# A change to a kernel

A Trainium2 kernel in raw Bass. Each change is traced through the code before it is run; then its result is given, and at the end why.

## The inputs

From the reference program:

~~~python
kernel_name = 'mk_conv_preact_d2_conv_nchw128_c6f1c3'
~~~

The reference program's inputs, by name, type and shape:

~~~text
x: float32 [104, 128, 16, 16]
L0_conv_w_in: float32 [384, 128]
L0_conv_b_in: float32 [384]
L0_conv_w_out: float32 [128, 128]
L0_conv_b_out: float32 [128]
L1_conv_w_down: float32 [128, 128, 9]
L1_conv_w_up: float32 [128, 128, 9]
L1_conv_w_right: float32 [128, 128, 9]
L1_conv_w_left: float32 [128, 128, 9]
~~~

## The kernel

This version passes the check below.

~~~python
from contextlib import ExitStack
import numpy as np
import concourse.bass as bass
from concourse import mybir
F32 = mybir.dt.float32
F32R = mybir.dt.float32r
ACT = mybir.ActivationFunctionType
ALU = mybir.AluOpType
AX = mybir.AxisListType
IMAGES, C, SIDE = 104, 128, 16
L = SIDE * SIDE
T = 26
B = IMAGES // T
HEADS = 4
DH = C // HEADS
SCALE = float(DH) ** -0.5
GROUP = C // 32
TAPS = 9
STEPS = SIDE - 1
QT = L // 128
UNITS = HEADS * QT
PARTS = 3 * DH
ROWS = PARTS + 2
W_Q, W_K, W_V, W_O, AVG, IDENT, BIAS = 0, 128, 256, 384, 512, 640, 768
B_Q, B_K, B_V, B_O = BIAS, BIAS + 1, BIAS + 2, BIAS + 3
SMALL = BIAS + 4
def neighbours():
    angles = [(0, 90), (0, -90)]
    for i in range(1, 4):
        angles += [(45 * j, -90 + 45 * i) for j in range(8)]
    angles = np.array(angles)
    d = np.abs(angles.reshape(T, 1, 2) - angles.reshape(1, T, 2))
    d = np.sum(np.minimum(d, 360 - d), axis=2)
    near = d == 45
    near[0, -8::2] = True
    near[-8::2, 0] = True
    near[1, 2:10:2] = True
    near[2:10:2, 1] = True
    return [[int(j) for j in np.argwhere(near[i]).reshape(-1)] for i in range(T)]
NEAR = neighbours()
def column(j, rings=(1, 2, 3)):
    return [2 + 8 * (i - 1) + j for i in rings]
ORDER = (column(1) + column(2, (2, 1, 3)) + column(0) + column(3) + column(7) + [0, 1]
         + column(4) + column(6, (1, 3, 2)) + column(5))
PREP = (column(1) + column(2, (2,)) + column(0, (2,)) + column(2, (1, 3)) + column(0, (1, 3)) + column(3)
        + [0, 1] + column(7) + column(4) + column(6) + column(5))
LEAD = 14
KEYS = [NEAR[m] for m in ORDER]
UNIT0 = [2 * sum(len(n) for n in KEYS[:p]) for p in range(T + 1)]
ALL_UNITS = UNIT0[T]
PAIRS = ALL_UNITS // 2
NEEDS = [max(PREP.index(m) for m in KEYS[p]) for p in range(T)]
LAST_USE = [max(p for p in range(T) if m in KEYS[p]) for m in range(T)]
assert sorted(ORDER) == sorted(PREP) == list(range(T))
for _j, _m in enumerate(PREP):
    assert LAST_USE[_m] < T + _j - LEAD
    assert _j - LEAD + 2 <= min(_p for _p in range(T) if _m in KEYS[_p]) - 2
PLACE = (list(range(4)) * T)[:20] + [0, 1, 2, 0, 1, 2]
PLACE_USES = [PLACE.count(k) for k in range(4)]
P_RING, S_RING = 4, 2
TILE = 4
def place_before(p):
    return max(q for q in range(-T, p) if PLACE[q % T] == PLACE[p])
def live(b, t):
    return not isinstance(b, int) or 0 <= b * T + t < IMAGES
def prepared(b, i):
    b, j = (b + 1, i - (T - LEAD)) if i >= T - LEAD else (b, i + LEAD)
    return (b, j) if not isinstance(b, int) or 0 <= b < B else None
def need(engine, semaphore, b, per_sample, count):
    if not isinstance(b, int):
        engine.wait_ge(semaphore, b * per_sample + count)
    elif b * per_sample + count > 0:
        engine.wait_ge(semaphore, b * per_sample + count)
def walk(engine, body):
    body(-1, range(8 * (T - LEAD - 1), 8 * T))
    body(0, range(8 * T))
    with engine.Fori(1, B - 1) as b:
        body(b, range(8 * T))
    body(B - 1, range(8 * T))
    body(B, range(20))
def build(nc, x, small, w_sweep, out):
    y_dram = nc.dram_tensor("y_after_attention", (IMAGES, C, L), F32, kind="Internal").ap()
    parts_dram = nc.dram_tensor("parts_of_k_and_q", (T, 4, C, L), F32, kind="Internal").ap()
    x_b = x.rearrange("(b t) c l -> b t c l", t=T)
    y_b = y_dram.rearrange("(b t) c l -> b t c l", t=T)
    x_all = x.rearrange("i c l -> c i l")
    y_all = y_dram.rearrange("i c l -> c i l")
    out_all = out.rearrange("i c l -> c i l")
    ctx = ExitStack()
    attention = ExitStack()
    with ctx:
        def sem(name):
            return ctx.enter_context(nc.semaphore(name))
        def sb(stack, name, shape, dt=F32):
            return stack.enter_context(nc.sbuf_tensor(name, shape, dt))
        cst = sb(ctx, "cst", [128, SMALL])
        stats = sb(ctx, "stats", [128, IMAGES, 6])
        work = sb(ctx, "work", [128, 5, IMAGES])
        norm = sb(ctx, "norm", [128, 2, IMAGES])
        out_bias = sb(ctx, "out_bias", [128, 1])
        ones = sb(ctx, "ones", [128, DH])
        kstack = sb(attention, "kstack", [128, T, HEADS, L], F32R)
        v = sb(attention, "v", [128, T, QT * C])
        probs = sb(attention, "probs", [128, P_RING, HEADS * L])
        sums = sb(attention, "sums", [128, S_RING, HEADS * L])
        qstack = sb(attention, "qstack", [128, 4, HEADS, L], F32R)
        x_k = sb(attention, "x_k", [128, 2, L])
        g = sb(attention, "g", [128, 2, L])
        kq = sb(attention, "kq", [128, 2, 2, L])
        parts = sb(attention, "parts", [128, 2, 4, L], F32R)
        x_t = sb(attention, "x_t", [128, 2, L])
        row_max = sb(attention, "row_max", [128, 2, UNITS, 2])
        neg_max = sb(attention, "neg_max", [128, UNITS])
        max_parts = sb(attention, "max_parts", [128, 2, 2 * UNITS], F32R)
        max_rows = sb(attention, "max_rows", [2 * UNITS, 2, 128], F32R)
        recip = sb(attention, "recip", [128, L])
        attn = sb(attention, "attn", [128, 2, L])
        y_t = sb(attention, "y_t", [128, 2, L])
        norm_b = sb(attention, "norm_b", [128, 2, T])
        attention.close()
        PI = 2 * T
        xs = [sb(ctx, f"xs{p}", [128, PI, SIDE, SIDE]) for p in range(2)]
        w_raw = sb(ctx, "w_raw", [128, 2, TAPS * C])
        w_hi = sb(ctx, "w_hi", [128, 4, TAPS * C], F32R)
        w_lo = sb(ctx, "w_lo", [128, 4, TAPS * C], F32R)
        row_hi = sb(ctx, "row_hi", [128, 2, SIDE * T], F32R)
        row_lo = sb(ctx, "row_lo", [128, 2, SIDE * T], F32R)
        y_back = sb(ctx, "y_back", [128, 2, 4 * L])
        ps_t = [ctx.enter_context(nc.psum_tensor(f"ps_t{i}", [128, 512], F32)) for i in range(3)]
        ps_m = [ctx.enter_context(nc.psum_tensor(f"ps_m{i}", [128, 512], F32)) for i in range(2)]
        ps_o = [ctx.enter_context(nc.psum_tensor(f"ps_o{i}", [128, 512], F32)) for i in range(2)]
        ps_x = ctx.enter_context(nc.psum_tensor("ps_x", [128, 512], F32))
        s_small = sem("small_loaded")
        s_const = sem("constants_set")
        s_pre = [sem(f"statistics_x_loaded{i}") for i in range(P_RING)]
        s_read = sem("statistics_x_read")
        s_link = sem("dve_step")
        s_mean = sem("channel_means_made")
        s_var = sem("channel_variances_made")
        s_veps = sem("group_variance_plus_eps_made")
        s_ob = sem("value_bias_projected")
        s_ob2 = sem("output_bias_made")
        s_avg = sem("group_average_made")
        s_rt = sem("square_root_made")
        s_norm = sem("norm_tables_made")
        s_normb = sem("norm_of_sample_ready")
        s_xk = [sem(f"x_to_prepare_loaded{i}") for i in range(2)]
        s_g = sem("g_made")
        s_kq = sem("k_and_q_projected")
        s_kqc = sem("k_and_q_copied")
        s_hi_p = sem("hi_parts_made")
        s_lo_p = sem("lo_parts_made")
        s_vp = sem("v_projected")
        s_v = sem("v_copied")
        s_wr = [sem(f"parts_written{i}") for i in range(2)]
        s_ks = [sem(f"keys_stacked{i}") for i in range(2)]
        s_xt = [sem(f"x_to_add_loaded{i}") for i in range(2)]
        s_qs = [sem(f"query_stacked{i}") for i in range(4)]
        s_ms = [sem(f"row_scores_made{i}") for i in range(2)]
        s_mr = [sem(f"row_max_made{i}") for i in range(2)]
        s_neg = sem("negative_max_made")
        s_mhi = sem("max_hi_made")
        s_mp = sem("max_parts_made")
        s_mt = sem("max_transposed")
        s_mc = sem("max_rows_copied")
        s_mk = [sem(f"max_stacked{i}") for i in range(2)]
        s_t = sem("scores_made")
        s_e = sem("exp_made")
        s_pv = sem("values_product_made")
        s_ps = sem("pair_summed")
        s_d = sem("row_sums_made")
        s_rc = sem("row_sums_inverted")
        s_n = sem("attention_divided")
        s_op = sem("output_projected")
        s_y = sem("y_made")
        s_st = sem("y_stats_made")
        s_ys = [sem(f"y_stored{i}") for i in range(2)]
        s_w = [sem(f"sweep_w_loaded{i}") for i in range(2)]
        s_whi = sem("sweep_w_hi_made")
        s_wsp = sem("sweep_w_split")
        s_yl = [sem(f"first_pair_y_loaded{i}") for i in range(2 * T // 4)]
        s_yl2 = sem("second_pair_y_loaded")
        s_xn = [sem(f"pair_normalised{i}") for i in range(2)]
        s_cv = [sem(f"conv_made{i}") for i in range(2)]
        s_new = [sem(f"new_row_made{i}") for i in range(2)]
        s_hi = [sem(f"row_hi_made{i}") for i in range(2)]
        s_lo = [sem(f"row_lo_made{i}") for i in range(2)]
        s_yb = [sem(f"y_reloaded{i}") for i in range(2)]
        s_yp = sem("pair_b_y_reloaded")
        s_fa = sem("first_pair_added")
        s_fb = sem("second_pair_added")
        s_out = sem("out_stored")
        HALF = T // 2
        FIRST_TILES = -(-T // TILE)
        TILES = IMAGES // TILE
        PG = PI // 4
        FINAL_SPLITS = 62
        FILL = 8 * (T - LEAD)
        def fill_tiles(b, s):
            if not isinstance(b, int) or b != -1 or s < FILL:
                return range(0)
            at = FIRST_TILES + 2 * (s - FILL) // 8
            return range(at, at + 1) if (s - FILL) % 4 == 0 and at < TILES else range(0)
        def filled(b, s):
            return isinstance(b, int) and b == -1 and s == 8 * T - 1
        block = ctx.enter_context(nc.Block())
        FIRST, REST, ALL = slice(0, T), slice(T, IMAGES), slice(0, IMAGES)
        def scores_until(p):
            return UNIT0[p % T + 1] + p // T * ALL_UNITS
        def store(queue, pair, k, added):
            queue.wait_ge(added, k + 1)
            queue.dma_start(out_all[:, pair * PI + 4 * k:pair * PI + 4 * k + 4, :],
                            xs[pair][:, 4 * k:4 * k + 4, :, :].rearrange("c i h w -> c i (h w)")
                            ).then_inc(s_out, 16)
        def parts_of(row, c):
            return row[:, c, :].rearrange("c (p i) -> c p i", i=T)
        def place(d, j):
            return j if d % 2 == 0 else j * -1 + STEPS
        def line(xp, c, d, at):
            one = xp[:, c * T:c * T + T, bass.ds(at, 1), :] if d < 2 else xp[:, c * T:c * T + T, :, bass.ds(at, 1)]
            return one.rearrange("c i a w -> c (a w) i") if d < 2 else one.rearrange("c i h a -> c (h a) i")
        @block.sync
        def _(sp):
            sp.dma_start(cst[:, :], small).then_inc(s_small, 16)
            def load_tile(n):
                if n >= P_RING:
                    sp.wait_ge(s_read, n - P_RING + 1)
                sp.dma_start(probs[:, n % P_RING, :].rearrange("c (i l) -> c i l", l=L),
                             x_all[:, TILE * n:TILE * n + TILE, :]).then_inc(s_pre[n % P_RING], 16)
            for n in range(FIRST_TILES):
                load_tile(n)
            def body(b, slots):
                for s in slots:
                    i, r = divmod(s, 8)
                    for n in fill_tiles(b, s):
                        load_tile(n)
                    if r == 0:
                        nxt = prepared(b, i + 1) if i + 1 < T else prepared(b + 1, 0)
                        if nxt:
                            bp, j = nxt
                            sp.dma_start(x_k[:, j % 2, :], x_b[bp][PREP[j], :, :]).then_inc(s_xk[j % 2], 16)
                        if live(b, i - 1):
                            db, p = divmod(i - 1, T)
                            if not prepared(b, i - 1):
                                need(sp, s_y, b + db, T, p - 1)
                            sp.dma_start(x_t[:, p % 2, :], x_b[b + db][ORDER[p], :, :]).then_inc(s_xt[p % 2], 16)
                    if r == 6 and prepared(b, i):
                        bp, j = prepared(b, i)
                        need(sp, s_lo_p, bp, T, j + 1)
                        sp.dma_start(parts_dram[PREP[j]].rearrange("k c l -> c k l"),
                                     parts[:, j % 2, :, :].bitcast(F32)).then_inc(s_wr[j % 2], 16)
                    before = prepared(b, i - 1)
                    if r == 7 and before:
                        bp, j = before
                        m = PREP[j]
                        need(sp, s_wr[j % 2], bp, 16 * HALF, 16 * (j // 2 + 1))
                        if not prepared(b, i):
                            need(sp, s_ks[j % 2], bp, 48 * HALF, 48 * (j // 2))
                        for row, part in enumerate((0, 1, 0)):
                            sp.dma_start(kstack[DH * row:DH * row + DH, m, :, :].bitcast(F32),
                                         parts_dram[m, part].rearrange("(h d) l -> d h l", d=DH)
                                         ).then_inc(s_ks[j % 2], 16)
                    if r == 5 and live(b, i + 3):
                        db, p = divmod(i + 3, T)
                        need(sp, s_t, b + db, 2 * ALL_UNITS, 2 * scores_until(place_before(p)))
                        for row, part in enumerate((2, 2, 3)):
                            sp.dma_start(qstack[DH * row:DH * row + DH, PLACE[p], :, :].bitcast(F32),
                                         parts_dram[ORDER[p], part].rearrange("(h d) l -> d h l", d=DH)
                                         ).then_inc(s_qs[PLACE[p]], 16)
            walk(sp, body)
            sp.wait_ge(s_st, IMAGES)
            for i in range(2):
                sp.wait_ge(s_ys[i], 16 * B * HALF)
            for d in range(2):
                sp.dma_start(w_raw[:, d, :], w_sweep[:, d, :]).then_inc(s_w[d], 16)
            for k in range(PG):
                sp.dma_start(xs[0][:, 4 * k:4 * k + 4, :, :].rearrange("c i h w -> c i (h w)"),
                             y_all[:, 4 * k:4 * k + 4, :]).then_inc(s_yl[k], 16)
            for d in range(2, 4):
                sp.wait_ge(s_wsp, d - 1)
                sp.dma_start(w_raw[:, d - 2, :], w_sweep[:, d, :]).then_inc(s_w[d - 2], 16)
            for k in range(PG):
                sp.dma_start(xs[1][:, 4 * k:4 * k + 4, :, :].rearrange("c i h w -> c i (h w)"),
                             y_all[:, PI + 4 * k:PI + 4 * k + 4, :]).then_inc(s_yl2, 16)
            for k in range(PG):
                if k >= 2:
                    sp.wait_ge(s_fa, k - 1)
                sp.dma_start(y_back[:, k % 2, :].rearrange("c (i l) -> c i l", l=L),
                             y_all[:, 4 * k:4 * k + 4, :]).then_inc(s_yb[k % 2], 16)
                if k >= 1:
                    store(sp, 0, k - 1, s_fa)
            store(sp, 0, PG - 1, s_fa)
            sp.wait_ge(s_out, 16 * PG)
            sp.dma_start(xs[0][:, :, :, :].rearrange("c i h w -> c i (h w)"),
                         y_all[:, PI:2 * PI, :]).then_inc(s_yp, 16)
            for k in range(PG):
                store(sp, 1, k, s_fb)
            sp.wait_ge(s_out, 16 * 2 * PG)
        @block.gpsimd
        def _(pool):
            pool.memset(ones[:, :], 1.0).then_inc(s_const, 1)
            pool.wait_ge(s_const, 1)
            pool.memset(kstack[PARTS:ROWS, :, :, :].bitcast(F32), 1.0).then_inc(s_const, 1)
            def body(b, slots):
                for s in slots:
                    i, r = divmod(s, 8)
                    if r == 5 and prepared(b, i):
                        bp, j = prepared(b, i)
                        need(pool, s_hi_p, bp, T, j + 1)
                        both = parts[:, j % 2, :, :].rearrange("c (a k) l -> c a k l", k=2)
                        nc.gpsimd.tensor_tensor(both[:, :, 1, :], kq[:, j % 2, :, :], both[:, :, 0, :].bitcast(F32),
                                                ALU.subtract).then_inc(s_lo_p, 1)
                    q, u = divmod(s - 2, 8)
                    if u % 2 == 0 and live(b, q) and u // 2 < len(KEYS[q % T]):
                        db, p = divmod(q, T)
                        n = UNIT0[p] // 2 + u // 2
                        need(pool, s_e, b + db, 2 * ALL_UNITS, 4 * n + 4)
                        need(pool, s_d, b + db, PAIRS, n - S_RING + 1)
                        nc.gpsimd.tensor_tensor(sums[:, n % S_RING, :], probs[:, 2 * n % P_RING, :],
                                                probs[:, (2 * n + 1) % P_RING, :], ALU.add).then_inc(s_ps, 1)
            walk(pool, body)
            pool.wait_ge(s_norm, 3)
            pool.wait_ge(s_yl2, 16 * PG)
            for i in range(PI):
                last = nc.gpsimd.tensor_scalar(xs[1][:, i, :, :], xs[1][:, i, :, :],
                                               norm[:, 0, PI + i:PI + i + 1], norm[:, 1, PI + i:PI + i + 1],
                                               ALU.mult, ALU.add)
            last.then_inc(s_xn[1], 1)
            for c in range(2):
                pool.wait_ge(s_lo[c], FINAL_SPLITS)
            for k in range(PG):
                pool.wait_ge(s_yb[k % 2], 16 * (k // 2 + 1))
                part = xs[0][:, 4 * k:4 * k + 4, :, :].rearrange("c i h w -> c (i h w)")
                nc.gpsimd.tensor_tensor(part, part, y_back[:, k % 2, :], ALU.add).then_inc(s_fa, 1)
        @block.scalar
        def _(act):
            def square_root(which, images):
                act.wait_ge(s_veps, which + 1)
                nc.scalar.activation(work[:, 3, images], work[:, 2, images], ACT.Sqrt).then_inc(s_rt, 1)
            square_root(0, FIRST)
            def body(b, slots):
                for s in slots:
                    i, r = divmod(s, 8)
                    if r == 4 and live(b, i + 1):
                        db, p = divmod(i + 1, T)
                        need(act, s_mc, b + db, T, p + 1)
                        for part in range(2):
                            act.dma_start(
                                qstack[PARTS + part:PARTS + part + 1, PLACE[p], :, :].bitcast(F32)
                                .rearrange("p h (k l) -> p (h k) l", l=128),
                                max_rows[UNITS * part:UNITS * part + UNITS, p % 2, :].bitcast(F32)
                            ).then_inc(s_mk[p % 2], 16)
                    if r == 4 and prepared(b, i):
                        bp, j = prepared(b, i)
                        need(act, s_kq, bp, T, j + 1)
                        need(act, s_lo_p, bp, T, j - 1)
                        for k, bias in enumerate((B_K, B_Q)):
                            nc.scalar.activation(kq[:, j % 2, k, :], ps_x[:, L * k:L * k + L], ACT.Identity,
                                                 bias=cst[:, bias:bias + 1]).then_inc(s_kqc, 1)
                        need(act, s_wr[j % 2], bp, 16 * HALF, 16 * (j // 2))
                        need(act, s_kqc, bp, 2 * T, 2 * j + 2)
                        both = parts[:, j % 2, :, :].rearrange("c (a k) l -> c a k l", k=2)
                        nc.scalar.activation(both[:, :, 0, :], kq[:, j % 2, :, :], ACT.Copy).then_inc(s_hi_p, 1)
                    if live(b, i) and i < T and r < 2 * len(KEYS[i]):
                        n = UNIT0[i] + r
                        for half in range(2):
                            need(act, s_t, b, 2 * ALL_UNITS, 2 * n + half + 1)
                            if half == 0:
                                need(act, s_pv, b, ALL_UNITS, n - P_RING + 1)
                                need(act, s_ps, b, PAIRS, (n - P_RING) // 2 + 1)
                            nc.scalar.activation(probs[:, n % P_RING, 512 * half:512 * half + 512],
                                                 ps_t[(2 * n + half) % 3][:, :], ACT.Exp,
                                                 scale=SCALE).then_inc(s_e, 1)
                    if r == 5 and prepared(b, i):
                        bp, j = prepared(b, i)
                        need(act, s_vp, bp, T, j + 1)
                        need(act, s_pv, bp - 1, ALL_UNITS, UNIT0[LAST_USE[PREP[j]] + 1])
                        nc.scalar.activation(v[:, PREP[j], :], ps_x[:, 0:QT * C], ACT.Copy).then_inc(s_v, 1)
                    if r == 2 and live(b, i - 2):
                        db, p = divmod(i - 2, T)
                        need(act, s_y, b + db, T, p + 1)
                        act.dma_start(y_b[b + db][ORDER[p], :, :], y_t[:, p % 2, :]).then_inc(s_ys[p % 2], 16)
                    if filled(b, s):
                        square_root(1, REST)
            walk(act, body)
            square_root(2, ALL)
            for pair in range(2):
                done, splits = 4 * STEPS * pair, FINAL_SPLITS * pair
                for d in range(4):
                    if d % 2 == 0:
                        if d == 0:
                            act.wait_ge(s_xn[pair], 1)
                        for c in range(2):
                            if splits:
                                act.wait_ge(s_lo[c], splits)
                            nc.scalar.activation(parts_of(row_hi, c), line(xs[pair], c, d, 0),
                                                 ACT.Copy).then_inc(s_hi[c], 1)
                        splits += 1
                    with act.Fori(1, STEPS + 1) as j:
                        for c in range(2):
                            act.wait_ge(s_new[c], j + done)
                            nc.scalar.activation(parts_of(row_hi, c), line(xs[pair], c, d, place(d, j)),
                                                 ACT.Copy).then_inc(s_hi[c], 1)
                    done += STEPS
                    splits += STEPS
        @block.vector
        def _(dve):
            vec = nc.vector
            links = [0]
            def link(ins):
                links[0] += 1
                ins.then_inc(s_link, 1)
                dve.wait_ge(s_link, links[0])
            def norm_tables(which, images):
                mean, var, t2, root, scratch = (work[:, i, images] for i in range(5))
                stat = [stats[:, images, k] for k in range(6)]
                scale, bias = norm[:, 0, images], norm[:, 1, images]
                link(vec.tensor_tensor(t2, stat[1], stat[4], ALU.subtract))
                link(vec.tensor_scalar(scratch, t2, 0.5, None, ALU.mult))
                link(vec.tensor_tensor(t2, scratch, scratch, ALU.mult))
                link(vec.tensor_tensor(var, stat[2], stat[5], ALU.add))
                link(vec.scalar_tensor_tensor(var, var, 1.0 / L, t2, ALU.mult, ALU.add))
                link(vec.tensor_tensor(scratch, stat[1], stat[4], ALU.add))
                vec.tensor_scalar(mean, scratch, 0.5, None, ALU.mult).then_inc(s_mean, 1)
                dve.wait_ge(s_avg, 2 * which + 1)
                link(vec.tensor_tensor(t2, mean, ps_x[:, images], ALU.subtract))
                link(vec.tensor_tensor(scratch, t2, t2, ALU.mult))
                link(vec.tensor_scalar(bias, ps_x[:, images], -1.0, None, ALU.mult))
                vec.tensor_tensor(var, scratch, var, ALU.add).then_inc(s_var, 1)
                dve.wait_ge(s_avg, 2 * which + 2)
                vec.tensor_scalar(t2, ps_x[:, slice(images.start + 128, images.stop + 128)], 1e-5, None,
                                  ALU.add).then_inc(s_veps, 1)
                dve.wait_ge(s_rt, which + 1)
                link(vec.reciprocal(scale, root))
                link(vec.tensor_tensor(scratch, scale, scale, ALU.mult))
                link(vec.tensor_tensor(scratch, scratch, t2, ALU.mult))
                link(vec.tensor_scalar(scratch, scratch, -0.5, 1.5, ALU.mult, ALU.add))
                link(vec.tensor_tensor(scale, scale, scratch, ALU.mult))
                vec.tensor_tensor(bias, bias, scale, ALU.mult).then_inc(s_norm, 1)
                dve.wait_ge(s_norm, which + 1)
            def read_tile(n):
                dve.wait_ge(s_pre[n % P_RING], 16 * (n // P_RING + 1))
                for k in range(TILE):
                    last = vec.bn_stats(stats[:, TILE * n + k, :], probs[:, n % P_RING, L * k:L * k + L])
                last.then_inc(s_read, 1)
            for n in range(FIRST_TILES):
                read_tile(n)
            dve.wait_ge(s_read, FIRST_TILES)
            dve.wait_ge(s_small, 16)
            dve.wait_ge(s_ob, 1)
            vec.tensor_scalar(out_bias[:, :], ps_x[:, 256:257], cst[:, B_O:B_O + 1], None, ALU.add).then_inc(s_ob2, 1)
            norm_tables(0, FIRST)
            def body(b, slots):
                def row_maxima(p, db, w):
                    for half in range(2):
                        n = len(KEYS[p][2 * half:2 * half + 2])
                        need(dve, s_ms[half], b + db, T * UNITS, UNITS * p + w + 1)
                        vec.tensor_reduce(row_max[:, p % 2, w, half:half + 1], ps_m[half][:, 0:n * L],
                                          AX.X, ALU.max).then_inc(s_mr[half], 1)
                def invert(p, db, piece):
                    part = slice(L // 4 * piece, L // 4 * piece + L // 4)
                    if piece == 0:
                        need(dve, s_d, b + db, PAIRS, UNIT0[p + 1] // 2)
                        need(dve, s_n, b + db, T, p)
                    vec.reciprocal(recip[:, part], ps_o[p % 2][:, L + part.start:L + part.stop]).then_inc(s_rc, 1)
                for s in slots:
                    i, r = divmod(s, 8)
                    prep = prepared(b, i)
                    for n in fill_tiles(b, s - 12):
                        read_tile(n)
                    if r == 3 and live(b, i + 1):
                        db, p = divmod(i + 1, T)
                        need(dve, s_mt, b + db, T, p + 1)
                        need(dve, s_mk[p % 2], b + db, 32 * HALF, 32 * (p // 2))
                        vec.tensor_copy(max_rows[:, p % 2, :], ps_x[0:2 * UNITS, 0:128]).then_inc(s_mc, 1)
                    q, w = divmod(s + 14, 8)
                    if live(b, q):
                        db, p = divmod(q, T)
                        row_maxima(p, db, w)
                        if w == UNITS - 1:
                            for half in range(2):
                                need(dve, s_mr[half], b + db, T * UNITS, UNITS * (p + 1))
                            vec.tensor_reduce(neg_max[:, :], row_max[:, p % 2, :, :], AX.X, ALU.max,
                                              negate=True).then_inc(s_neg, 1)
                            need(dve, s_mt, b + db, T, p - 1)
                            need(dve, s_neg, b + db, T, p + 1)
                            vec.tensor_copy(max_parts[:, p % 2, 0:UNITS], neg_max[:, :]).then_inc(s_mhi, 1)
                            need(dve, s_mhi, b + db, T, p + 1)
                            vec.tensor_tensor(max_parts[:, p % 2, UNITS:2 * UNITS], neg_max[:, :],
                                              max_parts[:, p % 2, 0:UNITS].bitcast(F32),
                                              ALU.subtract).then_inc(s_mp, 1)
                    if r == 1 and live(b, i - 2):
                        db, p = divmod(i - 2, T)
                        need(dve, s_op, b + db, T, p + 1)
                        need(dve, s_xt[p % 2], b + db, 16 * HALF, 16 * (p // 2 + 1))
                        need(dve, s_ys[p % 2], b + db, 16 * HALF, 16 * (p // 2))
                        vec.scalar_tensor_tensor(y_t[:, p % 2, :], ps_x[:, 0:L], out_bias[:, 0:1],
                                                 x_t[:, p % 2, :], ALU.add, ALU.add).then_inc(s_y, 1)
                    if r == 2 and prep:
                        bp, j = prep
                        m = PREP[j]
                        if j == 0:
                            vec.tensor_copy(norm_b[:, :, :], norm[:, :, bass.ds(bp * T, T)]).then_inc(s_normb, 1)
                            need(dve, s_normb, bp, 1, 1)
                        need(dve, s_xk[j % 2], bp, 16 * HALF, 16 * (j // 2 + 1))
                        need(dve, s_vp, bp, T, j - 1)
                        vec.tensor_scalar(g[:, j % 2, :], x_k[:, j % 2, :], norm_b[:, 0, m:m + 1],
                                          norm_b[:, 1, m:m + 1], ALU.mult, ALU.add).then_inc(s_g, 1)
                    if r == 2 and live(b, i - 2):
                        db, p = divmod(i - 2, T)
                        need(dve, s_y, b + db, T, p + 1)
                        vec.bn_stats(stats[:, bass.ds((b + db) * T + ORDER[p], 1), :].rearrange("c a k -> c (a k)"),
                                     y_t[:, p % 2, :]).then_inc(s_st, 1)
                    if 3 <= r < 7 and live(b, i - 1):
                        db, p = divmod(i - 1, T)
                        invert(p, db, r - 3)
                    if r == 7 and live(b, i - 1):
                        db, p = divmod(i - 1, T)
                        need(dve, s_rc, b + db, 4 * T, 4 * p + 4)
                        need(dve, s_op, b + db, T, p - 1)
                        vec.tensor_tensor(attn[:, p % 2, :], ps_o[p % 2][:, 0:L], recip[:, :],
                                          ALU.mult).then_inc(s_n, 1)
                    if filled(b, s):
                        dve.wait_ge(s_read, TILES)
                        norm_tables(1, REST)
            walk(dve, body)
            dve.wait_ge(s_st, IMAGES)
            norm_tables(2, ALL)
            for i in range(2):
                dve.wait_ge(s_ys[i], 16 * B * HALF)
            def split_weights(d):
                dve.wait_ge(s_w[d % 2], 16 * (d // 2 + 1))
                vec.tensor_copy(w_hi[:, d, :], w_raw[:, d % 2, :]).then_inc(s_whi, 1)
                dve.wait_ge(s_whi, d + 1)
                vec.tensor_tensor(w_lo[:, d, :], w_raw[:, d % 2, :], w_hi[:, d, :].bitcast(F32),
                                  ALU.subtract).then_inc(s_wsp, 1)
            split_weights(0)
            split_weights(1)
            for k in range(PG):
                dve.wait_ge(s_yl[k], 16)
                for i in range(4 * k, 4 * k + 4):
                    last = vec.tensor_scalar(xs[0][:, i, :, :], xs[0][:, i, :, :],
                                             norm[:, 0, i:i + 1], norm[:, 1, i:i + 1], ALU.mult, ALU.add)
            last.then_inc(s_xn[0], 1)
            for pair in range(2):
                done, splits = 4 * STEPS * pair, FINAL_SPLITS * pair
                def row_parts(c, d, at, count):
                    dve.wait_ge(s_hi[c], count)
                    vec.tensor_tensor(parts_of(row_lo, c), line(xs[pair], c, d, at),
                                      parts_of(row_hi, c).bitcast(F32), ALU.subtract).then_inc(s_lo[c], 1)
                for d in range(4):
                    if d % 2 == 0:
                        splits += 1
                        for c in range(2):
                            row_parts(c, d, 0, splits)
                    with dve.Fori(1, STEPS + 1) as j:
                        at = dve.snap(place(d, j))
                        for c in range(2):
                            dve.wait_ge(s_cv[c], j + done)
                            now = line(xs[pair], c, d, at)
                            vec.scalar_tensor_tensor(now, ps_t[c][:, 0:SIDE * T].rearrange("c (p i) -> c p i", i=T),
                                                     0.0, now, ALU.max, ALU.add).then_inc(s_new[c], 1)
                            row_parts(c, d, at, j + splits)
                    if pair == 0 and d == 0:
                        split_weights(2)
                        split_weights(3)
                    done += STEPS
                    splits += STEPS
            for c in range(2):
                dve.wait_ge(s_lo[c], 2 * FINAL_SPLITS)
            dve.wait_ge(s_yp, 16)
            for k in range(PG):
                part = xs[1][:, 4 * k:4 * k + 4, :, :].rearrange("c i h w -> c (i h w)")
                back = xs[0][:, 4 * k:4 * k + 4, :, :].rearrange("c i h w -> c (i h w)")
                vec.tensor_tensor(part, part, back, ALU.add).then_inc(s_fb, 1)
        @block.tensor
        def _(pe):
            mm = nc.tensor.matmul
            def group_averages(which, images):
                pe.wait_ge(s_mean, which + 1)
                mm(ps_x[:, images], cst[:, AVG:AVG + 128], work[:, 0, images], start=True, stop=True).then_inc(s_avg, 1)
                pe.wait_ge(s_var, which + 1)
                mm(ps_x[:, slice(images.start + 128, images.stop + 128)], cst[:, AVG:AVG + 128],
                   work[:, 1, images], start=True, stop=True).then_inc(s_avg, 1)
            pe.wait_ge(s_small, 16)
            mm(ps_x[:, 256:257], cst[:, W_O:W_O + 128], cst[:, B_V:B_V + 1], start=True, stop=True).then_inc(s_ob, 1)
            pe.wait_ge(s_ob2, 1)
            group_averages(0, FIRST)
            pe.wait_ge(s_const, 2)
            def body(b, slots):
                for s in slots:
                    i, r = divmod(s, 8)
                    prep = prepared(b, i)
                    q, w = divmod(s + 14, 8)
                    if live(b, q):
                        db, p = divmod(q, T)
                        h, qt = divmod(w, QT)
                        if w == 0:
                            for k in range(2):
                                need(pe, s_ks[k], b + db, 48 * HALF, 48 * ((NEEDS[p] - k) // 2 + 1))
                            need(pe, s_qs[PLACE[p]], b + db, 48 * PLACE_USES[PLACE[p]],
                                 48 * PLACE[:p + 1].count(PLACE[p]))
                        for half in range(2):
                            need(pe, s_mr[half], b + db, T * UNITS, UNITS * p + w)
                            for k, m in enumerate(KEYS[p][2 * half:2 * half + 2]):
                                last = mm(ps_m[half][:, L * k:L * k + L],
                                          qstack[0:PARTS, PLACE[p], h, 128 * qt:128 * qt + 128],
                                          kstack[0:PARTS, m, h, :], start=True, stop=True)
                            last.then_inc(s_ms[half], 1)
                    if live(b, i) and i < T and r < 2 * len(KEYS[i]):
                        n = UNIT0[i] + r
                        m, kt = KEYS[i][r // 2], r % 2
                        if r == 0:
                            need(pe, s_mk[i % 2], b, 32 * HALF, 32 * (i // 2 + 1))
                        for half in range(2):
                            need(pe, s_e, b, 2 * ALL_UNITS, 2 * n + half - 2)
                            for k in range(2):
                                last = mm(ps_t[(2 * n + half) % 3][:, L * k:L * k + L],
                                          kstack[0:ROWS, m, 2 * half + k, 128 * kt:128 * kt + 128],
                                          qstack[0:ROWS, PLACE[i], 2 * half + k, :], start=True, stop=True)
                            last.then_inc(s_t, 1)
                    q, u = divmod(s - 1, 8)
                    if live(b, q) and q < T and u < 2 * len(KEYS[q % T]):
                        db, p = divmod(q, T)
                        n = UNIT0[p] + u
                        m, kt = KEYS[p][u // 2], u % 2
                        if u == 0:
                            need(pe, s_n, b + db, T, p - 1)
                            need(pe, s_v, b + db, T, NEEDS[p] + 1)
                        need(pe, s_e, b + db, 2 * ALL_UNITS, 2 * n + 2)
                        for h in range(HEADS):
                            last = mm(ps_o[p % 2][DH * h:DH * h + DH, 0:L],
                                      v[:, m, C * kt + DH * h:C * kt + DH * h + DH],
                                      probs[:, n % P_RING, L * h:L * h + L],
                                      start=(u == 0), stop=(u == 2 * len(KEYS[p]) - 1), skip_group_check=True)
                        last.then_inc(s_pv, 1)
                    q, u = divmod(s - 4, 8)
                    if u % 2 == 0 and live(b, q) and u // 2 < len(KEYS[q % T]):
                        db, p = divmod(q, T)
                        n = UNIT0[p] // 2 + u // 2
                        need(pe, s_ps, b + db, PAIRS, n + 1)
                        for h in range(HEADS):
                            last = mm(ps_o[p % 2][DH * h:DH * h + DH, L:2 * L], ones[:, :],
                                      sums[:, n % S_RING, L * h:L * h + L],
                                      start=False, stop=(u // 2 == len(KEYS[p]) - 1), skip_group_check=True)
                        last.then_inc(s_d, 1)
                    if r == 0 and live(b, i - 2):
                        db, p = divmod(i - 2, T)
                        bank_read(b, i)
                        need(pe, s_n, b + db, T, p + 1)
                        mm(ps_x[:, 0:L], cst[:, W_O:W_O + 128], attn[:, p % 2, :], start=True, stop=True).then_inc(s_op, 1)
                    if r == 2 and live(b, i + 1):
                        db, p = divmod(i + 1, T)
                        if live(b, i - 2):
                            need(pe, s_y, b, T, i - 1)
                        else:
                            bank_read(b, i)
                        need(pe, s_mp, b + db, T, p + 1)
                        mm(ps_x[0:2 * UNITS, 0:128], max_parts[:, p % 2, :].bitcast(F32),
                           cst[:, IDENT:IDENT + 128], start=True, stop=True).then_inc(s_mt, 1)
                    if r == 3 and prep:
                        bp, j = prep
                        if live(b, i + 1):
                            db, p = divmod(i + 1, T)
                            need(pe, s_mc, b + db, T, p + 1)
                        else:
                            bank_read(b, i)
                        need(pe, s_ks[(j - 1) % 2], bp, 48 * HALF, 48 * ((j - 1) // 2))
                        need(pe, s_g, bp, T, j + 1)
                        mm(ps_x[:, 0:L], cst[:, W_K:W_K + 128], g[:, j % 2, :], start=True, stop=True)
                        mm(ps_x[:, L:2 * L], cst[:, W_Q:W_Q + 128], g[:, j % 2, :],
                           start=True, stop=True).then_inc(s_kq, 1)
                    if r == 5 and prep:
                        bp, j = prep
                        need(pe, s_kqc, bp, 2 * T, 2 * j + 2)
                        for kt in range(QT):
                            last = mm(ps_x[:, C * kt:C * kt + C], g[:, j % 2, 128 * kt:128 * kt + 128],
                                      cst[:, W_V:W_V + 128], start=True, stop=True)
                        last.then_inc(s_vp, 1)
                    if filled(b, s):
                        pe.wait_ge(s_v, LEAD)
                        group_averages(1, REST)
            def bank_read(b, i):
                if prepared(b, i - 1):
                    bp, j = prepared(b, i - 1)
                    need(pe, s_v, bp, T, j + 1)
                elif live(b, i):
                    need(pe, s_mc, b, T, i + 1)
            walk(pe, body)
            group_averages(2, ALL)
            for pair in range(2):
                done, splits = 0, FINAL_SPLITS * pair
                for d in range(4):
                    if pair == 0:
                        pe.wait_ge(s_wsp, d + 1)
                    if d % 2 == 0:
                        splits += 1
                    with pe.Fori(0, STEPS) as j:
                        for c in range(2):
                            pe.wait_ge(s_lo[c], j + splits)
                            taps = sorted(range(TAPS), key=lambda k: abs(k - TAPS // 2))
                            for k in taps:
                                shift = k - TAPS // 2
                                lo, hi = max(0, -shift) * T, (SIDE - max(0, shift)) * T
                                for w, row in ((w_hi, row_hi), (w_lo, row_hi), (w_hi, row_lo)):
                                    last = mm(ps_t[c][:, lo:hi], w[:, d, C * k:C * k + C],
                                              row[:, c, lo + shift * T:hi + shift * T],
                                              start=(k == taps[0] and w is w_hi and row is row_hi),
                                              stop=(k == taps[-1] and row is row_lo))
                            last.then_inc(s_cv[c], 1)
                    splits += STEPS
def kernel(x, L0_conv_w_in, L0_conv_b_in, L0_conv_w_out, L0_conv_b_out,
           L1_conv_w_down, L1_conv_w_up, L1_conv_w_right, L1_conv_w_left):
    import concourse.bacc as _bacc
    from concourse.bass_utils import run_bass_kernel_spmd as _run
    w_in = np.asarray(L0_conv_w_in)
    average = np.kron(np.eye(C // GROUP, dtype=np.float32), np.full((GROUP, GROUP), 1.0 / GROUP, np.float32))
    small = np.concatenate(
        [w_in[C * i:C * i + C].T for i in range(3)]
        + [np.asarray(L0_conv_w_out).T, average, np.eye(128, dtype=np.float32),
           np.asarray(L0_conv_b_in).reshape(3, C).T, np.asarray(L0_conv_b_out).reshape(C, 1)], axis=1)
    sweeps = np.stack([np.asarray(w) for w in (L1_conv_w_down, L1_conv_w_up, L1_conv_w_right, L1_conv_w_left)])
    arrays = {
        "x_dram": np.ascontiguousarray(np.asarray(x).reshape(IMAGES, C, L)),
        "small_dram": np.ascontiguousarray(small),
        "sweep_dram": np.ascontiguousarray(sweeps.transpose(2, 0, 3, 1).reshape(C, 4, TAPS * C)),
    }
    nc = _bacc.Bacc("TRN2", target_bir_lowering=False, num_devices=1)
    args = [nc.dram_tensor(name, a.shape, F32, kind="ExternalInput").ap() for name, a in arrays.items()]
    out = nc.dram_tensor("out_dram", (IMAGES, C, L), F32, kind="ExternalOutput").ap()
    build(nc, *args, out)
    r = _run(nc, [arrays], core_ids=[0])
    return r.results[0]["out_dram"].reshape(IMAGES, C, SIDE, SIDE)
~~~

## The check

Each version is built for the chip and then run in the instruction-level simulator with its race detector on. The run must end, and the outputs must be finite and agree with the reference within bounds. A version can fail by a data race, a semaphore race, a deadlock, NaN or inf, wrong values, a read of memory that it has not written, or a refusal by the build. The simulator fills memory that was never written with NaN and refuses most reads of bytes that still belong to an earlier tile.

## Change 1, to the kernel above

~~~diff
--- before.py
+++ after.py
@@ -197,12 +197,18 @@
         FINAL_SPLITS = 62
         FILL = 8 * (T - LEAD)
         def fill_tiles(b, s):
-            if not isinstance(b, int) or b != -1 or s < FILL:
+            if not filling(b) or s < FILL:
                 return range(0)
             at = FIRST_TILES + 2 * (s - FILL) // 8
             return range(at, at + 1) if (s - FILL) % 4 == 0 and at < TILES else range(0)
+        def filling(b):
+            return isinstance(b, int) and b == -1
+        def kq_bank(b, j):
+            return ps_t[2] if filling(b) and j % 2 else ps_x
+        def v_bank(b, j):
+            return ps_t[j % 2] if filling(b) else ps_x
         def filled(b, s):
-            return isinstance(b, int) and b == -1 and s == 8 * T - 1
+            return filling(b) and s == 8 * T - 1
         block = ctx.enter_context(nc.Block())
         FIRST, REST, ALL = slice(0, T), slice(T, IMAGES), slice(0, IMAGES)
         def scores_until(p):
@@ -229,16 +235,23 @@
                              x_all[:, TILE * n:TILE * n + TILE, :]).then_inc(s_pre[n % P_RING], 16)
             for n in range(FIRST_TILES):
                 load_tile(n)
+            def load_x(b, j):
+                sp.dma_start(x_k[:, j % 2, :], x_b[b][PREP[j], :, :]).then_inc(s_xk[j % 2], 16)
+            load_x(0, 0)
+            load_x(0, 1)
             def body(b, slots):
                 for s in slots:
                     i, r = divmod(s, 8)
                     for n in fill_tiles(b, s):
                         load_tile(n)
+                    if r == 3 and filling(b) and prepared(b, i):
+                        bp, j = prepared(b, i)
+                        sp.wait_ge(s_g, j + 1)
+                        load_x(bp, j + 2)
                     if r == 0:
                         nxt = prepared(b, i + 1) if i + 1 < T else prepared(b + 1, 0)
-                        if nxt:
-                            bp, j = nxt
-                            sp.dma_start(x_k[:, j % 2, :], x_b[bp][PREP[j], :, :]).then_inc(s_xk[j % 2], 16)
+                        if nxt and not (isinstance(nxt[0], int) and nxt[0] == 0 and nxt[1] < LEAD + 2):
+                            load_x(*nxt)
                         if live(b, i - 1):
                             db, p = divmod(i - 1, T)
                             if not prepared(b, i - 1):
@@ -355,7 +368,7 @@
                         need(act, s_kq, bp, T, j + 1)
                         need(act, s_lo_p, bp, T, j - 1)
                         for k, bias in enumerate((B_K, B_Q)):
-                            nc.scalar.activation(kq[:, j % 2, k, :], ps_x[:, L * k:L * k + L], ACT.Identity,
+                            nc.scalar.activation(kq[:, j % 2, k, :], kq_bank(b, j)[:, L * k:L * k + L], ACT.Identity,
                                                  bias=cst[:, bias:bias + 1]).then_inc(s_kqc, 1)
                         need(act, s_wr[j % 2], bp, 16 * HALF, 16 * (j // 2))
                         need(act, s_kqc, bp, 2 * T, 2 * j + 2)
@@ -375,7 +388,7 @@
                         bp, j = prepared(b, i)
                         need(act, s_vp, bp, T, j + 1)
                         need(act, s_pv, bp - 1, ALL_UNITS, UNIT0[LAST_USE[PREP[j]] + 1])
-                        nc.scalar.activation(v[:, PREP[j], :], ps_x[:, 0:QT * C], ACT.Copy).then_inc(s_v, 1)
+                        nc.scalar.activation(v[:, PREP[j], :], v_bank(b, j)[:, 0:QT * C], ACT.Copy).then_inc(s_v, 1)
                     if r == 2 and live(b, i - 2):
                         db, p = divmod(i - 2, T)
                         need(act, s_y, b + db, T, p + 1)
@@ -587,6 +600,13 @@
             pe.wait_ge(s_ob2, 1)
             group_averages(0, FIRST)
             pe.wait_ge(s_const, 2)
+            def row_scores(b, p, w, half):
+                h, qt = divmod(w, QT)
+                need(pe, s_mr[half], b, T * UNITS, UNITS * p + w)
+                for k, m in enumerate(KEYS[p][2 * half:2 * half + 2]):
+                    last = mm(ps_m[half][:, L * k:L * k + L], qstack[0:PARTS, PLACE[p], h, 128 * qt:128 * qt + 128],
+                              kstack[0:PARTS, m, h, :], start=True, stop=True)
+                last.then_inc(s_ms[half], 1)
             def body(b, slots):
                 for s in slots:
                     i, r = divmod(s, 8)
@@ -594,19 +614,12 @@
                     q, w = divmod(s + 14, 8)
                     if live(b, q):
                         db, p = divmod(q, T)
-                        h, qt = divmod(w, QT)
                         if w == 0:
                             for k in range(2):
                                 need(pe, s_ks[k], b + db, 48 * HALF, 48 * ((NEEDS[p] - k) // 2 + 1))
                             need(pe, s_qs[PLACE[p]], b + db, 48 * PLACE_USES[PLACE[p]],
                                  48 * PLACE[:p + 1].count(PLACE[p]))
-                        for half in range(2):
-                            need(pe, s_mr[half], b + db, T * UNITS, UNITS * p + w)
-                            for k, m in enumerate(KEYS[p][2 * half:2 * half + 2]):
-                                last = mm(ps_m[half][:, L * k:L * k + L],
-                                          qstack[0:PARTS, PLACE[p], h, 128 * qt:128 * qt + 128],
-                                          kstack[0:PARTS, m, h, :], start=True, stop=True)
-                            last.then_inc(s_ms[half], 1)
+                        row_scores(b + db, p, w, 0)
                     if live(b, i) and i < T and r < 2 * len(KEYS[i]):
                         n = UNIT0[i] + r
                         m, kt = KEYS[i][r // 2], r % 2
@@ -619,6 +632,10 @@
                                           kstack[0:ROWS, m, 2 * half + k, 128 * kt:128 * kt + 128],
                                           qstack[0:ROWS, PLACE[i], 2 * half + k, :], start=True, stop=True)
                             last.then_inc(s_t, 1)
+                    q, w = divmod(s + 14, 8)
+                    if live(b, q):
+                        db, p = divmod(q, T)
+                        row_scores(b + db, p, w, 1)
                     q, u = divmod(s - 1, 8)
                     if live(b, q) and q < T and u < 2 * len(KEYS[q % T]):
                         db, p = divmod(q, T)
@@ -660,21 +677,28 @@
                            cst[:, IDENT:IDENT + 128], start=True, stop=True).then_inc(s_mt, 1)
                     if r == 3 and prep:
                         bp, j = prep
-                        if live(b, i + 1):
+                        if filling(b):
+                            need(pe, s_kqc, bp, 2 * T, 2 * j - 2)
+                        elif live(b, i + 1):
                             db, p = divmod(i + 1, T)
                             need(pe, s_mc, b + db, T, p + 1)
                         else:
                             bank_read(b, i)
                         need(pe, s_ks[(j - 1) % 2], bp, 48 * HALF, 48 * ((j - 1) // 2))
                         need(pe, s_g, bp, T, j + 1)
-                        mm(ps_x[:, 0:L], cst[:, W_K:W_K + 128], g[:, j % 2, :], start=True, stop=True)
-                        mm(ps_x[:, L:2 * L], cst[:, W_Q:W_Q + 128], g[:, j % 2, :],
+                        bank = kq_bank(b, j)
+                        mm(bank[:, 0:L], cst[:, W_K:W_K + 128], g[:, j % 2, :], start=True, stop=True)
+                        mm(bank[:, L:2 * L], cst[:, W_Q:W_Q + 128], g[:, j % 2, :],
                            start=True, stop=True).then_inc(s_kq, 1)
                     if r == 5 and prep:
                         bp, j = prep
-                        need(pe, s_kqc, bp, 2 * T, 2 * j + 2)
+                        if filling(b):
+                            need(pe, s_v, bp, T, j - 1)
+                        else:
+                            need(pe, s_kqc, bp, 2 * T, 2 * j + 2)
+                        bank = v_bank(b, j)
                         for kt in range(QT):
-                            last = mm(ps_x[:, C * kt:C * kt + C], g[:, j % 2, 128 * kt:128 * kt + 128],
+                            last = mm(bank[:, C * kt:C * kt + C], g[:, j % 2, 128 * kt:128 * kt + 128],
                                       cst[:, W_V:W_V + 128], start=True, stop=True)
                         last.then_inc(s_vp, 1)
                     if filled(b, s):
~~~

### Trace

1. The hunks in order.
   - Helpers: `filling(b)`, `kq_bank`, `v_bank`. For b = -1, the k/q projections use `ps_x` (even j) or `ps_t[2]` (odd j), and v uses `ps_t[j % 2]`.
   - Sync queue: `load_x(0, 0)` and `load_x(0, 1)` go up front. At r == 3 of the fill, `load_x(bp, j + 2)` follows a wait on `s_g`. The r == 0 load is skipped for batch 0, j < LEAD + 2. Touches `x_k`, `s_xk`.
   - Scalar: the k/q and v copies read the chosen banks.
   - Tensor: the row scores move into `row_scores`, half 0 before the `ps_t` scores and half 1 after. Touches `ps_m`, `s_mr`, `s_ms`.
   - Tensor, prep: in the fill, `s_kqc` ≥ 2j-2 replaces `s_mc`/`bank_read`, and `s_v` ≥ j-1 replaces `s_kqc` ≥ 2j+2.

2. Fill indices. `walk` calls `body(-1, range(88, 208))`, so i runs from 11 to 25. `prepared(-1, 11)` gives (-1, 25), which is rejected; i = 12..25 gives (0, 0)..(0, 13). `filling` is defined after `fill_tiles` in the same scope, but is resolved only when called. For a `Fori` index, `isinstance(b, int)` is false and every bank is `ps_x`. Both scalar and tensor pass the loop's `b`, not `bp`, so they agree on the bank.

3. Is each x sample loaded exactly once? Up front: 0 and 1. At i = 12 (j = 0) sample 2; at i = 18 (j = 6) sample 8; at i = 25 (j = 13) sample 15. The r == 0 branch skips nxt = (0, 0)..(0, 15), including (0, 14) from `prepared(b + 1, 0)` and (0, 15) at b = 0, i = 0. At b = 0, i = 1 it loads (0, 16). So no gap and no repeat, and `16 * (j // 2 + 1)` on `s_xk[j % 2]` counts correctly.

4. Can two loads share an `s_xk` in flight, or overwrite `x_k` early? Load j+2 follows `sp.wait_ge(s_g, j + 1)`, and g of j is made after its own `s_xk` wait. So load j has landed and been read. For sample 16 at b = 0, i = 1, r = 0, the sync queue has passed `need(sp, s_lo_p, bp, T, j + 1)` with j = 14 at i = 0, r = 6. That follows from hi, from k/q, and from g of 14. Safe.

5. Does the new `s_g` wait close a cycle? Sync slot 8i+3 waits for vector slot 8i+2. At i = 12 the vector queue needs `s_xk[0]` ≥ 16, which was issued up front. Tile reads at vector slot s need the load issued at sync slot s-12. At i = 24, vector slot 194 first runs row maxima of p = 0, which needs tensor slot 194. That needs `s_qs` from sync slot 189 and keys with NEEDS[0] ≤ 10 (by the assert), stacked at sync slot 191 at the latest. At i = 25, vector slot 202 needs p = 1: queries from sync slot 197, keys up to 11 from slot 199. All precede sync slot 203. No cycle.

6. k/q banks. For j the tensor queue waits for `s_kqc` ≥ 2j-2, meaning both copies of samples 0..j-2 are complete. The bank was last used by j-2, so j = 2 waits for 2 (sample 0 out of `ps_x`) and j = 13 waits for 24 (sample 11 out of `ps_t[2]`). For j = 0 there is no such wait, and `ps_x` held the group averages. Their vector reads precede `norm_tables(0)`'s final wait, and g of 0 comes after it; `need(pe, s_g, bp, T, j + 1)` orders that. `ps_t[2]` at j = 1 has no earlier user.

7. v banks. `need(pe, s_v, bp, T, j - 1)` covers copies 0..j-2, and `ps_t[j % 2]` was last used by j-2. At j = 13 it waits for 12, so sample 11 is copied. Meanwhile the scalar engine reads `ps_x`, `ps_t[2]` or the other `ps_t`; each [128, 512] F32 tensor fills 2 KiB, one bank. No tensor write meets a scalar read in one bank, which matters because the Trainium skill's PSUM page says the chip does not arbitrate such a meeting but raises an error.

8. The removed `s_mc` wait: the max transpose of p = 0 writes `ps_x` at i = 25, r = 2. Beforehand, `bank_read(-1, 25)` waits for `s_v` ≥ 13; the scalar queue had already waited for `s_kqc` ≥ 26 before that copy, so sample 12 in `ps_x` is read. Who next writes `ps_x`? k/q of 13 goes to `ps_t[2]`, then `group_averages(1, REST)` at slot 207. It waits for `s_v` ≥ LEAD = 14. The scalar queue at i = 25, r = 4 waits `s_mc` ≥ 1 before the v copy of 13 at r = 5, so the vector read of the transpose is finished. That suspicion is closed by the scalar line `need(act, s_mc, b + db, T, p + 1)`.

9. First scores at b = 0, slot 0 write `ps_t[0]`, `ps_t[1]`, with `s_e` counts of -2 and -1, so no wait; the third has 0. Could v or k/q still sit there? The same `pe.wait_ge(s_v, LEAD)` at slot 207 covers all v copies, and k/q copies of 13 transitively (`s_kqc` ≥ 28 was waited by the scalar queue before its hi copy). Ordered.

10. Return to `ps_x` at b = 0, i = 0: the transpose of p = 1 needs `s_mp` ≥ 2, produced by the vector queue after `norm_tables(1)`, so the averages have been read. k/q of 14 then needs `s_mc` ≥ 2, and v of 14 needs `s_kqc` ≥ 30. Intact.

11. Other hazards the looser fill might expose. g: vector waits `s_vp` ≥ j-1, so the v matmul of j-2, and its k/q before it in PE order, are done (the tensor page says matmuls complete in program order). kq: scalar waits `s_lo_p` ≥ j-1. parts: scalar waits `s_wr`. Each has its own guard.

12. Row scores split. The waits on `s_ks` and `s_qs` at w == 0 stay before half 0, and half 1 comes later on the same queue. Each half waits for its own `s_mr[half]` at UNITS·p + w before rewriting `ps_m[half]`. Names: the second block recomputes q, w, db, p; later blocks recompute theirs. Row scores of p end at slot 8p-7, before its scores at 8p, so the `s_t` wait guarding `qstack` still covers them.

13. Does the split deadlock? Vector slot s, half 1, now follows scores of slot s, which need exps of scalar slot s-1 at the latest. At r = 4 that queue waits `s_mc` from vector slot 8i+3, where the copy comes before the row maxima and so needs tensor slots up to 8i+2. The scores of slot 8i+5 depend on it, no earlier one. At r = 2 the `s_y` wait needs vector slot 8i+1. For r == 0, `s_mk` comes from scalar slot 8(i-1)+4. Sync at i = 20 waits for scores ending at slot 167, whose inputs were issued earlier. Every edge points backward.

14. Weighing: no fault found. The riskiest new access is `group_averages(1)` overwriting `ps_x` without the old `s_mc` wait; it closes through the scalar queue's `s_mc` wait before `s_v` 14. Values are unchanged. The forecast is a pass, with a residual risk of an overlooked ordering.

Verdict before the run: it passes the check (chance of passing: 88 in 100).

### Result

The version passed the check.

## Why change 1 passed

A near version deadlocked:

~~~text
DeadlockException: Deadlock detected!
simulate(): machine quiescent with 6 timeline(s) still parked — deadlock:
  Core 0: DVE waits for SP, SP waits for PL, PL waits for ACT, ACT waits for DVE.
  The program has branches, so an instruction said to be still to come may never run.
  Core 0: DVE is stuck at I-10558 (EventSemaphore, just before kernel.py:520): x_to_prepare_loaded0 (Sem117) is 208 and must be >= 224. SP I-561 (DMACopy, kernel.py:239) would add 16, but comes 125 instructions after I-366, where SP is stuck; 17 more instructions would add to it.
[cut]
~~~

From that version to this one:

~~~diff
--- before.py
+++ after.py
@@ -251,5 +251,5 @@
                     if r == 0:
                         nxt = prepared(b, i + 1) if i + 1 < T else prepared(b + 1, 0)
-                        if nxt and nxt[1] > LEAD + 1 or nxt and not (isinstance(b, int) and b <= 0):
+                        if nxt and not (isinstance(nxt[0], int) and nxt[0] == 0 and nxt[1] < LEAD + 2):
                             load_x(*nxt)
                         if live(b, i - 1):
~~~

The easiest place to break is the rule that decides which r == 0 loads to skip, since the fill and the two loads up front already bring samples 0 to 15 of batch 0. The line that keeps it right tests the sample's own batch: `nxt[0] == 0 and nxt[1] < LEAD + 2`. At b = 0, i = 11, nxt is (1, 0), so it is loaded.

The near version tested the loop's b instead: `nxt[1] > LEAD + 1 or nxt and not (isinstance(b, int) and b <= 0)`. At b = 0 that skips every (1, j) met there, j = 0 to 13 and then (1, 14) from i = 25. The message fits. Batch 0 gives `x_to_prepare_loaded0` 13 even samples, 13 × 16 = 208. The vector queue's wait for sample (1, 0) is 16 × 13 + 16 = 224. SP I-561 is likely a later load inside the `Fori` body, which SP never reaches because it waits, through PL and ACT, for DVE.

The deciding rule comes from the code: each wait counts on one load per sample. The banks hold for the reasons in steps 6 to 10: `s_kqc` ≥ 2j-2, `s_v` ≥ j-1, and the scalar queue's `s_mc` wait before the v copy of sample 13.

The trace in hindsight. Steps 6 to 10 decided it for the banks and steps 3 to 5 for the loads. Step 3's "So no gap and no repeat" is true, but its walk stopped in batch 0 and never tried nxt = (1, 0), the case where the near version fails; step 14 ranked a different place as riskiest.

Step 13 is false in "Every edge points backward": at i = 20, r = 5 the sync queue is in slot 165 and waits for scores that end in slot 167, two slots forward. It is harmless, because that tensor work's queries and keys were issued before slot 165.

The pass settles the doubts over deadlock and bank reuse in the simulator; the chip was not run.

To carry over. When preloading replaces some loads of a pipelined loop, test the skip condition against the batch and index of the item being loaded, and walk it across the first batch boundary, counting the semaphore against the next batch's first wait.
